# A change to a kernel

A Trainium2 kernel in raw Bass. Each change is traced through the code before it is run; then its result is given, and at the end why.

## The inputs

From the reference program:

~~~python
kernel_name = 'mk_gnn_ffn_d1_gnn_r32_45f451'
~~~

The reference program's inputs, by name, type and shape:

~~~text
x: float32 [3125, 256]
src: int32 [50000]
dst: int32 [50000]
edge_weight: float32 [50000]
L0_gnn_W1: float32 [256, 256]
L0_gnn_b1: float32 [256]
L0_gnn_W2: float32 [256, 256]
L0_gnn_b2: float32 [256]
L0_gnn_eps: float32 [1]
L0_gnn_offset: float32 [256]
L0_gnn_scale: float32 [256]
L0_ffn_Wr: float32 [256, 8]
L0_ffn_br: float32 [8]
L0_ffn_ln_g: float32 [8, 256]
L0_ffn_ln_b: float32 [8, 256]
L0_ffn_W1: float32 [8, 256, 1024]
L0_ffn_b1: float32 [8, 1024]
L0_ffn_W2: float32 [8, 1024, 256]
L0_ffn_b2: float32 [8, 256]
~~~

## The kernel

This version passes the check below. Parts that the changes do not touch are left out, as marked.

~~~python
from contextlib import ExitStack
import numpy as np
import concourse.bass as bass
from concourse import mybir
ALU = mybir.AluOpType
ACT = mybir.ActivationFunctionType
AX_X = mybir.AxisListType.X
F32 = mybir.dt.float32
F16 = mybir.dt.float16
BF16 = mybir.dt.bfloat16
I32 = mybir.dt.int32
U32 = mybir.dt.uint32
U8 = mybir.dt.uint8
P = 128
def moe_gnn_program(nc, x, src, dst, edge_weight, gW1, gb1, gW2, gb2, geps, goffset, gscale,
                    Wr, br, ln_g, ln_b, W1, b1, W2, b2, sum_d):
    N, D = x.shape
    E = src.shape[0]
    NE, _, H = W1.shape
    KC, HC = D // P, H // P
    NT = (N + P - 1) // P
    LAST = N - (NT - 1) * P
    NB = NT
    EC = (E + P - 1) // P
    EFULL = E // P
    EREST = E - EFULL * P
    CH = (80, 104, 104, EC - 288)
    NCH = len(CH)
    HB = 8
    T0 = [sum(CH[:c]) for c in range(NCH)]
    SN = [-(-(C + NB - 1) // HB) * HB for C in CH]
    SB = [sum(SN[:c]) for c in range(NCH)]
    STEPS = sum(SN)
    CMAX = max(CH) + max(CH) % 2
    assert max(SN) <= P and all(t % HB == 0 for t in T0)
    RG = 20
    RING = 32
    LEAD = 2 * HB
    SWB = 3
    LAG = 5
    SR = 2 * HB
    PACK = 4
    KOFF = (NT // 2 + 1) * P
    BIG = float(1 << 20)
    SHIFT = 14
    LOW = 11
    XSCALE = 1024.0
    KTOP = 2
    LN_EPS, GNN_EPS = 1e-5, 1e-10
    RC = KTOP * NT
    FT = (N * KTOP + NE * (P - 1)) // P
    XR = 4
    FT += -FT % XR
    WSCALE = 32.0
    WE = 2 * KC * H
    assert WE == 2 * HC * D
    LATE = (4, 5, 6, 0, 1, 2, 7, 3)
    G = 5
    assert NT % G == 0
    xl_d = nc.dram_tensor("xl_d", (N, 2 * D), F16, kind="Internal").ap()
    xn_d = nc.dram_tensor("xn_d", (N + P, D), F32, kind="Internal").ap()
    biasrow_d = nc.dram_tensor("biasrow_d", (3, D), BF16, kind="Internal").ap()
    with ExitStack() as ctx:
        def sb(name, shape, dt):
            return ctx.enter_context(nc.sbuf_tensor(name, shape, dt))
        def sem(name):
            return ctx.enter_context(nc.semaphore(name))
        bank = [ctx.enter_context(nc.psum_tensor(f"bank{i}", [P, 512], F32)) for i in range(8)]
        Wall = sb("Wall", [P, 2 * NE * WE], F16)
        RA = sb("RA", [P, (NT + 1) * D], F32)
        RB = sb("RB", [P, NT * D], F32)
# ... lines 72 to 74 left out
        def f32view(t, at, n):
            return t[:, 2 * at:2 * (at + n)].bitcast(F32)
        Wbytes = Wall[:, :].bitcast(U8)
        def weights(at, const, n):
            return Wbytes[:, bass.ds(at + 2 * const, 2 * n)].bitcast(F16)
        def w2_part(e, a, part):
            pieces = Wall[:, W2BASE + e * WE + a * 2 * H:W2BASE + e * WE + (a + 1) * 2 * H]
            return pieces.rearrange("p (c two d) -> p c two d", two=2, d=D)[:, :, part, :]
# ... lines 83 to 94 left out
        gb2_rows = f32view(Wall, at, D // 2).bitcast(BF16)[0:3, :]
# ... lines 96 to 118 left out
        PAY = 4
# ... lines 120 to 143 left out
        tile_hot = [f32view(Wall, at + k * P, P) for k in range(2, 4)]
# ... lines 145 to 147 left out
        after = f32view(Wall, at, P).bitcast(F16)[0:NB, :]
        at += P
        row_t = f32view(Wall, at, P)[0:1, :]
# ... lines 151 to 173 left out
        SWF = SWB * HB * P
        TABF = STEPS + STEPS // PACK
        REPF = P
        XEARLY = (NT * D - SWF - TABF - REPF) // D
# ... lines 178 to 194 left out
        def w2_staged(g, a):
            return late_stages[late_stage(g)][:, a * H:(a + 1) * H].rearrange("p (c d) -> p c d", d=D)
# ... lines 197 to 199 left out
        ones = sb("ones", [P, P], F32)
# ... lines 201 to 212 left out
        small = sb("small", [P, 4 * P], F32)
        exp_tab = sb("exp_tab", [1, FT // XR], I32)
        exp_row = sb("exp_row", [1, FT + XR + FT // XR], F32)
        biasT = sb("biasT", [P, P], F32)
        b1T = sb("b1T", [P, NE * HC], F32)
        gb2raw = sb("gb2raw", [P, KC], F32)
        gb2parts = sb("gb2parts", [P, 3, KC], BF16)
        b2_tab = stage[:, 0:NE * D]
        spare = sb("spare", [P, 1], F32)
        slot_tok = sb("slot_tok", [P, FT], I32)
        slot_gate = sb("slot_gate", [P, FT], F32)
        eps1 = sb("eps1", [P, 1], F32)
        Wr_sb = sb("Wr_sb", [P, KC, NE], F32)
        br_bc = sb("br_bc", [P, NE], F32)
        lnt = sb("lnt", [P, 4, NT], F32)
        rstd = sb("rstd", [P, NT], F32)
        nmr = sb("nmr", [P, NT], F32)
        mean1 = sb("mean1", [P, NT], F32)
        warm = sb("warm", [P, 1], F32)
        ends = sb("ends", [P, 1], F32)
        stats = small[:, 0:NT * 6].rearrange("p (t s) -> p t s", s=6)
        at = NT * 6
        cnt, cprev, first = (small[:, at + 32 * k:at + 32 * (k + 1)] for k in range(3))
        at += 96
        room_i, room_f = small[:, at:at + 33].bitcast(I32), small[:, at + 34:at + 67]
        at += 68
        past = small[0:32, at:at + P].bitcast(F16)
        assert at + P <= 4 * P
        rows_in = stage[:, 0:P]
        e_key, e_idx = (stage[:, (k + 1) * 400:(k + 1) * 400 + EC].bitcast(I32) for k in range(2))
        ew = stage[:, 1200:1200 + EC]
        rt = gbuf[:, :, :].rearrange("p a d -> p (a d)")
        def rslice(k, n):
            return rt[:, 200 * k:200 * k + n]
        lg = rslice(0, NT * NE).rearrange("p (t e) -> p t e", e=NE)
        eq = rslice(1, NT * NE).rearrange("p (t e) -> p t e", e=NE)
        cand = rslice(2, NT * NE).rearrange("p (t e) -> p t e", e=NE)
        topv = rslice(3, 2 * NT).rearrange("p (k t) -> p k t", k=2)
        topi = rslice(4, 2 * NT).rearrange("p (k t) -> p k t", k=2)
        r_ok = rslice(5, NT)
        r_e = rslice(6, NT)
        gate = rt[:, 900:900 + 2 * NT].rearrange("p (k t) -> p k t", k=2)
        r_oh = rt[:, 1400:1400 + NE * RC // 2].bitcast(F16)
        r_cum = rt[:, 1600:1600 + NE * RC // 2].bitcast(F16)
        r_pos = rt[:, 0:NE * RC]
        r_posf = rslice(2, RC)
        pos_hi, pos_lo, node_no = (rt[:, 450 + 50 * k:450 + 50 * k + RC] for k in range(3))
        pos_n = rslice(3, RC).bitcast(I32)
        slot_lo = RB[:, :].rearrange("p (c n) -> p c n", n=P)
        slot_hi = RA[:, 0:RC * 2 * FT].rearrange("p (c k n) -> p c k n", k=2, n=FT)
        SCH = RC // 5
# ... lines 264 to 312 left out
        xl_stored = sem("xl_stored")
        spare_zeroed = sem("spare_zeroed")
        counts_ready = sem("counts_ready")
        counts_mm = sem("counts_mm")
        ends_mm = sem("ends_mm")
        room_ready = sem("room_ready")
        past_ready = sem("past_ready")
        table_mm = sem("table_mm")
        bias_mm = sem("bias_mm")
        payload_set = sem("payload_set")
        steps_built = sem("steps_built")
        lanes_built = sem("lanes_built")
        words_built = sem("words_built")
        sort_mm = sem("sort_mm")
        recs_taken = sem("recs_taken")
        gathered = [sem(f"gathered{j}") for j in range(RING)]
        sw_built = sem("sw_built")
        agg_mm = sem("agg_mm")
        agg_added = sem("agg_added")
        staged = [sem(f"staged{k}") for k in range(2)]
        staged_late = [staged[0], sem("staged_late")]
        w_hi = sem("w_hi")
        w_done = sem("w_done")
        b1_mm = sem("b1_mm")
        mlp_in = sem("mlp_in")
        t_mm = sem("t_mm")
        t_out = sem("t_out")
        h1_mm = sem("h1_mm")
        h1_out = sem("h1_out")
        h2_mm = sem("h2_mm")
        h2_relu = sem("h2_relu")
# ... lines 344 to 360 left out
        gb2_in = sem("gb2_in")
        gb2_ready = sem("gb2_ready")
# ... lines 363 to 377 left out
        FULL = (NT - 1) * P
        STORES = 16 * 2 * (NT // G + 1)
        def agg_out(n):
            return bank[1 + n // 2 % 3][:, n % 2 * D:(n % 2 + 1) * D]
        def by_act(t):
            return t >= NT - 2 * G and t % 2 == 1
        def normalised(engine, t):
            n = sum(by_act(k) for k in range(t + 1))
            engine.wait_ge(norm_out, t + 1 - n)
            if n:
                engine.wait_ge(norm_act, n)
        DEEP = NT // 2 // 4 * 4
        def turned_in(t):
            if t < DEEP + 2:
                return t % 2, t - 2
            return t % 4, t - 4
        def groups(c):
            return (CH[c] + RG - 1) // RG
        def group_cols(c, k):
            return range(k * RG, min((k + 1) * RG, CH[c]))
        def sort_tick(c, k):
            return 1 + k * (CH[c] - 22) // CH[c + 1]
        def records_tick(c):
            return sort_tick(c, CH[c + 1] - 1) + 3
        def rank_ticks(c):
            n, whole = groups(c), CH[c - 2] if c > 1 else CH[0] - HB + 5
            gap = 3 if whole > 60 else 2
            m = gap * n
            names = ("total", "start", "base", "ends", "codes", "row", "spread", "place", "table", "take")
            ticks = (2, 4, 6, 9, 12, 15, 16, 18, 20, 23) if whole > 60 else (2, 3, 4, 5, 6, 7, 8, 9, 10, 11)
            at = dict(gap=gap, **{name: m + tick for name, tick in zip(names, ticks)})
            every = (whole - 6 - at["take"]) // n
            at.update(every=every, words=at["take"] + every * (n - 1) + 2)
            assert at["words"] <= whole - 3 and at["take"] - at["place"] <= 2 * every
            return at
        def part_of(i, first, every, n):
            k, off = divmod(i - first, every)
            return k if off == 0 and 0 <= k < n else None
        CONV = [(e, a) for e in range(NE) for a in range(2)]
        CONV_LOAD = {e: e + e // (NE - 1) for e in range(NE)}
        CONV_AT = {6 + 6 * j: j for j in range(len(CONV))}
        assert max(CONV_AT) < CH[-1]
        def late_stage(g):
            return g % 2 if g < NE - 2 else 0
        def late_staged(g):
            n = sum(late_stage(j) == late_stage(g) for j in range(g + 1))
            return n if late_stage(g) else n + sum(load % 2 == 0 for load in CONV_LOAD.values())
        late_tick = lambda j: 8 + 16 * j // 13
        LATE_AT = {late_tick(j): j for j in range(2 * (len(LATE) - 1))}
        def late_load_tick(g):
            last = [j for j in range(g) if late_stage(j) == late_stage(g)]
            return late_tick(2 * last[-1] + 1) + 1 if last else 0
        @block.sync
        def _(sp):
            sp.wait_ge(const_done, 1)
            for a, t in ((src, e_key), (dst, e_idx), (edge_weight, ew)):
                sp.dma_start(t[:, 0:EFULL], a[0:EFULL * P].rearrange("(p c) -> p c", c=EFULL)).then_inc(edges_in, 16)
            for a, t in ((src, e_key), (dst, e_idx), (edge_weight, ew)):
                sp.dma_start(t[0:EREST, EFULL:EC], a[EFULL * P:E].rearrange("(p c) -> p c", c=1)).then_inc(edges_in, 16)
            sp.wait_ge(const_done, 2)
            for g in range(NT // G):
                full = G - 1 if g == NT // G - 1 else G
                at = g * G * P
                sp.dma_start(x_in[:, G * g:G * g + full, :], x[at:at + full * P, :].rearrange("(t p) d -> p t d", p=P)
# ... lines 442 to 450 left out
            sp.dma_start(br_bc[:, :], br.partition_broadcast(P)).then_inc(small_in, 16)
            sp.dma_start(gb2raw[:, :], gb2.rearrange("(p c) -> p c", p=P)).then_inc(gb2_in, 16)
            for g in range(NT // G):
                sp.wait_ge(xl_done, G * (g + 1))
                full = G - 1 if g == NT // G - 1 else G
                at = g * G * P
                sp.dma_start(xl_d[at:at + full * P, :].rearrange("(t p) d -> p t d", p=P), x_parts[:, G * g:G * g + full, :]
                             ).then_inc(xl_stored, 16)
            sp.dma_start(xl_d[FULL:N, :], x_parts[0:LAST, NT - 1, :]).then_inc(xl_stored, 16)
            zrow = zero_h[:, :].bitcast(F32)
            for rows in (xn_d, sum_d):
                for h in range(KC):
                    sp.dma_start(rows[N:N + P, h * P:(h + 1) * P], zrow).then_inc(spare_zeroed, 16)
            sp.wait_ge(xl_stored, 16 * (NT // G + 1))
            sp.wait_ge(acc_set, NT // G)
            sp.dma_start(gw1, gW1.rearrange("(c p) n -> p c n", p=P)).then_inc(mlp_in, 16)
            sp.dma_start(gw2, gW2.rearrange("(c p) n -> p c n", p=P)).then_inc(mlp_in, 16)
            sp.dma_start(gsc_bc, gscale.partition_broadcast(P)).then_inc(mlp_in, 16)
            sp.dma_start(gof_bc, goffset.partition_broadcast(P)).then_inc(mlp_in, 16)
            sp.dma_start(x1[:, 0:XEARLY, :], x[0:XEARLY * P, :].rearrange("(t p) d -> p t d", p=P)).then_inc(x_early, 16)
            sp.wait_ge(gb2_ready, 1)
            sp.dma_start(biasrow_d.rearrange("k (p c) -> p k c", p=P), gb2parts[:, :, :]).then_inc(gb2_in, 16)
            sp.wait_ge(gb2_in, 32)
            sp.dma_start(gb2_rows, biasrow_d).then_inc(mlp_in, 16)
            sp.wait_ge(payload_set, 1)
            sp.wait_ge(bias_mm, 2)
            def load_w1(e, n):
                sp.dma_start(stages[n % 2].rearrange("p (c h) -> p c h", c=KC),
                             W1[e, :, :].rearrange("(c p) h -> p c h", p=P)).then_inc(staged[n % 2], 16)
            def load_w2(g):
                before = [j for j in range(g) if late_stage(j) == late_stage(g)]
                if late_stage(g) and not before:
                    sp.wait_ge(agg_added, STEPS)
                else:
                    sp.wait_ge(w_done, len(CONV) + (2 * (before[-1] + 1) if before else 0))
                sp.dma_start(late_stages[late_stage(g)].rearrange("p (c d) -> p c d", c=HC),
                             W2[LATE[g], :, :].rearrange("(c p) d -> p c d", p=P)).then_inc(staged_late[late_stage(g)], 16)
            for e, n in CONV_LOAD.items():
                if n == 1:
                    sp.wait_ge(recs_taken, NCH)
                if e >= 2:
                    sp.wait_ge(w_done, 2 * (e - 1) if e < NE - 1 else 2 * e)
                load_w1(e, n)
            load_w2(0)
            sp.wait_ge(x1_cleared, 1)
            sp.dma_start(x1[:, XEARLY:NT - 1, :], x[XEARLY * P:FULL, :].rearrange("(t p) d -> p t d", p=P)).then_inc(x_late, 16)
            sp.dma_start(x1[0:LAST, NT - 1, :], x[FULL:N, :]).then_inc(x_late, 16)
            def store_rows(g, rows, dst_d, ready):
                if ready is norm_out:
                    normalised(sp, G * (g + 1) - 1)
                else:
                    sp.wait_ge(ready, G * (g + 1))
                last = g == NT // G - 1
                full = G - 1 if last else G
                at = g * G * P
                sp.dma_start(dst_d[at:at + full * P, :].rearrange("(t p) d -> p t d", p=P),
                             rows[:, G * g:G * g + full, :]).then_inc(rows_stored, 16)
                if last:
                    sp.dma_start(dst_d[FULL:N, :], rows[0:LAST, NT - 1, :]).then_inc(rows_stored, 16)
            for n in range(NT + 3 * G):
                for g in range(1, len(LATE)):
                    if n == late_load_tick(g):
                        load_w2(g)
                if n >= 2 * G - 1 and (n + 1) % G == 0 and (n + 1) // G - 2 < NT // G:
                    store_rows((n + 1) // G - 2, x1, sum_d, x1_done)
                if n >= 2 * G + 2 and (n - 2) % G == 0 and (n - 2) // G - 2 < NT // G:
                    store_rows((n - 2) // G - 2, xn, xn_d, norm_out)
            sp.wait_ge(w_done, len(CONV) + 2 * len(LATE))
# ... lines 519 to 522 left out
        def _(pool):
            steps = [0]
            def link(ins):
                steps[0] += 1
                ins.then_inc(pool_step, 1)
                pool.wait_ge(pool_step, steps[0])
# ... lines 529 to 570 left out
            link(pool.tensor_copy(rep, iota_i[:, 0:2 * P].rearrange("p (n c) -> p n c", c=2)))
            pool.memset(lane_h[:, EC:], 0.0)
            link(pool.memset(step_h[:, EC:], 0.0))
            pool.nop().then_inc(const_done, 1)
            link(pool.tensor_copy(own_rep, own_h.rearrange("p (b a) -> p b a", a=1).to_broadcast([N2, NB, RG])))
            link(pool.tensor_copy(blk_rep, iota_h[:, 0:NB].rearrange("p (b a) -> p b a", a=1).to_broadcast([P, NB, RG])))
            pool.nop().then_inc(const_done, 1)
            for n in range(NT + 1):
                if n < NT:
                    pool.wait_ge(hi_rows, n + 1)
                    pool.tensor_scalar(x_in[:, n, :], x_in[:, n, :], rstd[:, n:n + 1], nmr[:, n:n + 1], ALU.mult, ALU.add
                                       ).then_inc(xl_rows, 1)
                if n:
                    pool.wait_ge(xl_rows, n)
                    pool.tensor_tensor(x_parts[:, n - 1, D:2 * D], x_in[:, n - 1, :], x_parts[:, n - 1, 0:D], ALU.subtract
                                       ).then_inc(xl_done, 1)
            pool.memset(RA[:, :], 0.0).then_inc(acc_zeroed, 1)
            pool.wait_ge(xl_stored, 16 * (NT // G + 1))
            for c in range(NCH):
                pool.wait_ge(recs_taken, c + 1)
                for t in range(T0[c], T0[c] + CH[c]):
                    if t >= RING:
                        of = max(k for k in range(NCH) if T0[k] <= t - RING)
                        k = t - RING - T0[of]
                        pool.wait_ge(agg_mm, SB[of] + (SN[of] if k == CH[of] - 1 else k + NB))
                    pool.indirect_dma_start(
                        out=ring[:, t % RING * 2 * D:(t % RING + 1) * 2 * D], out_offset=None, in_=xl_d,
                        in_offset=bass.IndirectOffsetOnAxis(ap=rec_i[:, t:t + 1].bitcast(U32), axis=0),
                    ).then_inc(gathered[t % RING], 16)
            def shift(g):
                rows = x1[:, G * g:G * (g + 1), :]
                pool.tensor_tensor(rows, rows, gof_bc.rearrange("p (a d) -> p a d", a=1).to_broadcast([P, G, D]),
                                   ALU.add).then_inc(x_shift, 1)
            pool.wait_ge(mlp_in, 80)
            pool.wait_ge(x_early, 16)
            pool.wait_ge(agg_added, STEPS)
            for t in range(NT):
                pool.tensor_tensor(acc[:, t, :], acc[:, t, :], acc_odd[:, t * D:(t + 1) * D], ALU.add).then_inc(acc_sum, 1)
                if t >= 2 * G - 1 and (t + 1) % G == 0:
                    g = (t + 1) // G - 2
                    if g == XEARLY // G:
# ... lines 612 to 627 left out
            def node_rows(t):
                return bass.IndirectOffsetOnAxis(ap=slot_tok[:, t:t + 1].bitcast(U32), axis=0)
            def gather(t):
                pool.indirect_dma_start(out=xs[t % XR], out_offset=None, in_=xn_d, in_offset=node_rows(t)
                                        ).then_inc(xs_in[t % XR], 16)
# ... lines 633 to 647 left out
        def _(pe):
# ... lines 649 to 656 left out
            def column_counts(c, k):
                pe.wait_ge(oh_built, sum(groups(j) for j in range(c)) + k + 1)
                for t in group_cols(c, k):
                    m = mm(ranks[0:NB, t:t + 1], e_oh[c % 2][:, :, t], one_h[:, 0:1], start=True, stop=True)
                m.then_inc(col_counts, 1)
            def starts_of_blocks(c):
                pe.wait_ge(totals_ready, c + 1)
                mm(ranks[0:NB, 160:161], above[0:NB, 0:NB], incl[:, CH[c] - 1:CH[c]], start=True, stop=True).then_inc(block_starts, 1)
            def ends_of_pairs(c):
                pe.wait_ge(pairs_ready, c + 1)
                mm(ranks[0:NB, 164:165], upto[0:NB, 0:NB], pairs_n, start=True, stop=True).then_inc(pair_ends, 1)
            def row_of_codes(c):
                pe.wait_ge(codes_ready, c + 1)
                mm(ranks[0:1, 192:192 + SN[c]], down_h, sel[:, 0:SN[c]], start=True, stop=True)
                mm(ranks[0:1, 320:320 + SN[c]], delta_h, sel[:, 0:SN[c]], start=True, stop=True)
                mm(ranks[0:SN[c], 450:451], sel[:, 0:SN[c]], delta_h, start=True, stop=True).then_inc(code_row, 1)
            def places(c, k):
                n = sum(groups(j) for j in range(c)) + k
                cols = group_cols(c, k)
                w = len(cols) * NB
                pe.wait_ge(spread_built, n + 1)
                if n >= 2:
                    pe.wait_ge(place_taken, n - 1)
                o = bank[4 + n % 2][:, 0:w].rearrange("p (b t) -> p b t", b=NB)
                mm(o, above_big[:, :], e_oh[c % 2][:, :, cols[0]:cols[-1] + 1], start=True, stop=False)
                mm(o, unit_h, spread_d[n % 3][:, :, 0:len(cols)], start=False, stop=True).then_inc(place_mm, 1)
            def rank_part(c, i):
                at = rank_ticks(c)
# ... lines 685 to 695 left out
                    places(c, k)
            def sort_step(c, k):
                n, s = T0[c] + k, (T0[c] + k) % SR
                if n % HB == 0:
                    pe.wait_ge(lanes_built, n // HB + 1)
                pe.wait_ge(words_built, n + 1)
                if c and k == 0:
                    pe.wait_ge(idx_out, c)
                mm(bank[0][:, 0:PAY * SN[c]], lo_hot[:, n // HB % 2, n % HB // 2, :, n % 2],
                   hi_word[:, s, 0:2 * SN[c]].bitcast(F16), start=k == 0, stop=k == CH[c] - 1).then_inc(sort_mm, 1)
            def turn_indices(c):
                pe.wait_ge(idx_out, c + 1)
                nc.tensor.transpose(misc[0:SN[c], 0:P], idx_s[:, 0:SN[c]], ident[:, :]).then_inc(idx_turned, 1)
            def indices_by_tile(c):
                pe.wait_ge(idx_back, c + 1)
                mm(misc[:, P:P + CH[c]], idx_t[0:SN[c], :], tile_hot[c % 2][0:SN[c], 0:CH[c]], start=True, stop=True).then_inc(idx_mm, 1)
            words = {}
            def ring_slot(c, i):
                h, k = divmod(SB[c] + i, PACK)
                if k == 0:
                    if i == 0:
                        pe.wait_ge(steps_ready, c + 1)
                    words[h] = nc.s_assert_within(pe.value_load(slot_tab[0:1, h:h + 1]), min_val=0, max_val=RING ** PACK - 1,
                                                  skip_runtime_bounds_check_because="a word holds PACK slots of the ring")
                return (words[h] // RING ** k) % RING * (2 * D)
            def agg_step(c, i):
                n = SB[c] + i
                at = pe.snap(ring_slot(c, i))
                pe.wait_ge(sw_built, n + 1)
                if n % 2 == 0 and n >= 6:
                    pe.wait_ge(agg_added, n - 4)
                if i < CH[c]:
                    t = T0[c] + i
                    pe.wait_ge(gathered[t % RING], 16 * (t // RING + 1))
                o = agg_out(n)
                high, low = (Sw[:, n // HB % SWB, k, n % HB // 2, :, n % 2] for k in range(2))
                mm(o, high, ring[:, bass.ds(at, D)], start=True, stop=False)
                mm(o, low, ring[:, bass.ds(at, D)], start=False, stop=False)
                mm(o, high, ring[:, bass.ds(at + D, D)], start=False, stop=True).then_inc(agg_mm, 1)
            def ln_b_product(j):
                e, a = CONV[j]
                load = CONV_LOAD[e]
                pe.wait_ge(staged[load % 2], 16 * (load // 2 + 1))
                if j:
                    pe.wait_ge(w_done, j)
                for hc in range(HC // 2):
                    for kc in range(KC):
                        w = kc * H + (HC // 2 * a + hc) * P
                        m = mm(misc[:, hc:hc + 1], stages[load % 2][:, w:w + P],
                               biasT[:, 80 + KC * e + kc:81 + KC * e + kc], start=kc == 0, stop=kc == KC - 1)
                m.then_inc(b1_mm, 1)
# ... lines 747 to 749 left out
            pe.wait_ge(w_peak, 1)
            mm(misc[0:1, 0:P], w_max[:, 0:1], ident[:, :], start=True, stop=True).then_inc(w_rows, 1)
            ends_of_pairs(0)
            pe.wait_ge(w_tops, 1)
            mm(misc[:, 200:201], ones[0:1, :], w_top, start=True, stop=True).then_inc(scale_mm, 1)
            row_of_codes(0)
            pe.wait_ge(const_done, 4)
# ... lines 757 to 759 left out
            pe.wait_ge(scale_ready, 1)
            nc.tensor.transpose(misc[:, 0:P], rows_in, ident[:, :]).then_inc(bias_mm, 1)
            for i in range(CH[0]):
                sort_step(0, i)
# ... lines 764 to 768 left out
            for c in range(NCH):
                k = 0
                for i in range(SN[c]):
# ... lines 772 to 782 left out
                    if c + 1 == NCH and i + 1 in CONV_AT:
                        ln_b_product(CONV_AT[i + 1])
            pe.wait_ge(agg_added, STEPS)
            pe.wait_ge(mlp_in, 80)
            for n in range(-2, NT + 2 * G + 4):
                t = n + 2
# ... lines 789 to 835 left out
            mm(misc[:, 32:32 + NE], ones[:, :], cnt[:, 0:NE], start=True, stop=True)
            mm(misc[0:NE, 64:65], cnt[:, 0:NE], ones[:, 0:1], start=True, stop=True).then_inc(counts_mm, 1)
            pe.wait_ge(room_ready, 1)
            mm(misc[0:NE, 96:97], upto[0:NE, 0:NE], room_f[0:NE, 32:33], start=True, stop=True).then_inc(ends_mm, 1)
            pe.wait_ge(past_ready, 1)
            mm(misc[0:1, 128:128 + FT], one_h32[0:NE, :], past[0:NE, 0:FT], start=True, stop=True).then_inc(table_mm, 1)
            for c in range(RC):
                if c % 2 == 0:
# ... lines 844 to 850 left out
            def turn(t, q, n):
                pe.wait_ge(xs_in[q], 16 * n)
                pe.wait_ge(fx_split, t + 1)
                for kc in range(KC):
                    m = nc.tensor.transpose(bank[6 + q % 2][:, kc * P:kc * P + P], xs[q][:, kc * P:kc * P + P], ident[:, :])
                m.then_inc(ft_mm, 1)
            def experts(group):
                word = pe.value_load(exp_tab[0:1, bass.ds(group, 1)], min_val=0, max_val=NE ** (XR + 2) - 1)
                return [(word // NE ** k) % NE for k in range(XR + 2)]
# ... lines 860 to 886 left out
            def up(t, q, ex):
                e = pe.snap(ex * (2 * WE))
                for hc in range(HC):
                    up_part(t, q, e, hc)
            def down(t, q, ex):
                e = pe.snap(ex * (2 * WE))
                for hc in range(HC):
                    down_part(t, q, e, hc)
            def up_and_down(tu, qu, exu, td, qd, exd):
                eu = pe.snap(exu * (2 * WE))
                ed = pe.snap(exd * (2 * WE))
                for hc in range(HC):
                    up_part(tu, qu, eu, hc)
                    down_part(td, qd, ed, hc)
# ... lines 901 to 923 left out
        def _(act):
            act.nop().then_inc(gelu_done, 4)
            def root(nth, lo, hi):
                act.wait_ge(var_ready, nth)
                act.activation(rstd[:, lo:hi], lnt[:, 2, lo:hi], ACT.Sqrt).then_inc(root_done, 1)
            passed = lambda t: x_parts[:, t, 0:D].bitcast(BF16)
            for t in range(NT):
                if t % G == 0:
                    act.wait_ge(x_group[t // G], 32 if t // G == NT // G - 1 else 16)
                last = act.activation(passed(t), x_in[:, t, :], ACT.Copy, accum_out=lnt[:, 3, t:t + 1])
            last.then_inc(sums_done, 1)
# ... lines 935 to 950 left out
            def words(n):
                act.wait_ge(steps_built, n // HB + 1)
                S = SN[max(c for c in range(NCH) if T0[c] <= n)]
                for k in range(2):
                    last = act.activation(hi_word[:, n % SR, k * S:(k + 1) * S], hi_hot[:, n // HB % 2, n % HB // 2, 0:S, n % 2],
                                          ACT.Copy, scale=pay[k][:, n:n + 1])
                last.then_inc(words_built, 1)
            def sw_low(n):
                act.wait_ge(sw_hi, n // HB + 1)
                high, low = (Sw[:, n // HB % SWB, k, n % HB // 2, :, n % 2] for k in range(2))
                act.activation(low, high, ACT.Copy,
                               scale=rec_r[:, n:n + 1]).then_inc(sw_built, 1)
# ... lines 963 to 977 left out
            def w1_high(e, a, load):
                act.wait_ge(staged[load % 2], 16 * (load // 2 + 1))
                if e == NE - 1:
                    assert load % 2 == 0
                    act.wait_ge(w_done, 2 * e)
                act.activation(Wall[:, e * WE + a * H:e * WE + (a + 1) * H], stages[load % 2][:, a * H:(a + 1) * H], ACT.Copy,
                               scale=biasT[:, 64 + KC * e + a:65 + KC * e + a]).then_inc(w_hi, 1)
            def w2_high(g, a):
                act.wait_ge(staged_late[late_stage(g)], 16 * late_staged(g))
                act.activation(w2_part(LATE[g], a, 0), w2_staged(g, a), ACT.Copy, scale=WSCALE).then_inc(w_hi, 1)
            act.wait_ge(g_scaled, 1)
            act.wait_ge(recs_taken, NCH)
            for i in range(SN[-1]):
                if SB[-1] + i + LEAD < STEPS:
# ... lines 992 to 995 left out
            def late(j):
                e = LATE[j // 2]
                if e == 0 and j % 2 == 0:
                    act.wait_ge(acc_sum, NT)
                if e == NE - 1 and j % 2 == 0:
                    act.wait_ge(w_done, len(CONV) + j)
                w2_high(j // 2, j % 2)
            act.wait_ge(agg_added, STEPS)
            for n in range(-2, NT + 2 * G + 4):
                t = n + 2
# ... lines 1006 to 1058 left out
            def x_high(t, q):
                act.wait_ge(ft_mm, 2 + t + 1)
                act.wait_ge(up_mm, 2 * t + 2)
                act.activation(xhi[q], bank[6 + q][:, 0:D], ACT.Copy).then_inc(fx_hi, 1)
            def expert_word(group):
                return act.value_load(exp_tab[0:1, bass.ds(group, 1)], min_val=0, max_val=NE ** (XR + 2) - 1)
            def gelu(t, q, word, k):
                e = act.snap((word // NE ** k) % NE * HC)
                act.wait_ge(h_split, t + 1)
                for hb in range(2):
                    act.wait_ge(up_mm, 4 + 2 * t + hb + 1)
                    for hc in range(HC // 2 * hb, HC // 2 * (hb + 1)):
                        m = act.activation(h32[q][:, hc * P:hc * P + P], bank[2 * q + hb][:, (hc % 4) * P:(hc % 4) * P + P],
                                           ACT.Gelu, bias=b1T[:, bass.ds(e + hc, 1)], scale=1.0 / WSCALE)
                    m.then_inc(gelu_done, 1)
            def y_scale(t, q):
                act.wait_ge(y_out, 2 + t + 1)
                act.activation(ysb[q], ysb[q], ACT.Copy, scale=slot_gate[:, bass.ds(t, 1)]).then_inc(y_scaled, 1)
# ... lines 1077 to 1097 left out
        def _(dve):
            steps = [0]
            def link(ins):
                steps[0] += 1
                ins.then_inc(dve_step, 1)
                dve.wait_ge(dve_step, steps[0])
# ... lines 1104 to 1112 left out
            def column_hots(c, k):
                cols = group_cols(c, k)
                n, c0 = len(cols), T0[c] + k * RG
                number = blk_rep[:, :, 0:n] if c else iota_h[:, 0:NB].rearrange("p (b a) -> p b a", a=1).to_broadcast([P, NB, n])
                dve.tensor_tensor(e_oh[c % 2][:, :, cols[0]:cols[-1] + 1], number,
                                  blk_h[:, c0:c0 + n].rearrange("p (a t) -> p a t", a=1).to_broadcast([P, NB, n]),
                                  ALU.is_equal).then_inc(oh_built, 1)
            def totals(c):
                C = CH[c]
                dve.wait_ge(col_counts, sum(groups(j) for j in range(c + 1)))
                link(dve.tensor_tensor_scan(incl[:, 0:C], ones[0:NB, 0:C], ranks[0:NB, 0:C], 0.0, ALU.mult, ALU.add))
                dve.nop().then_inc(totals_ready, 1)
            def bases(c):
                C = CH[c]
# ... lines 1127 to 1140 left out
            def codes(c):
                C, S = CH[c], SN[c]
# ... lines 1143 to 1157 left out
            def step_table(c):
                C, S = CH[c], SN[c]
# ... lines 1160 to 1176 left out
            def spread(c, k):
                cols = group_cols(c, k)
                n, w = sum(groups(j) for j in range(c)) + k, len(cols)
                if n >= 3:
                    dve.wait_ge(place_mm, n - 2)
                own = own_rep[:, :, 0:w] if c else own_h.rearrange("p (b a) -> p b a", a=1).to_broadcast([N2, NB, w])
                dve.tensor_tensor(spread_d[n % 3][:, :, 0:w], own,
                                  base_h[:, cols[0]:cols[-1] + 1].rearrange("p (a t) -> p a t", a=1).to_broadcast([N2, NB, w]),
                                  ALU.mult).then_inc(spread_built, 1)
            def take_places(c, k):
                cols = group_cols(c, k)
                n, w = sum(groups(j) for j in range(c)) + k, len(cols)
                dve.wait_ge(place_mm, n + 1)
                dve.tensor_reduce(pos_f[:, cols[0]:cols[-1] + 1], bank[4 + n % 2][:, 0:w * NB].rearrange("p (b t) -> p t b", b=NB),
                                  AX_X, ALU.max).then_inc(place_taken, 1)
            def lanes(c):
                C, c0 = CH[c], T0[c]
                dve.wait_ge(place_taken, sum(groups(j) for j in range(c + 1)))
                link(dve.tensor_scalar(pos_i[:, 0:C], pos_f[:, 0:C], -BIG, None, ALU.add))
                link(dve.tensor_scalar(pos_j[:, 0:C], pos_i[:, 0:C], P - 1, None, ALU.bitwise_and))
                link(dve.tensor_scalar(lane_h[:, c0:c0 + C], pos_j[:, 0:C], float(P), None, ALU.add))
                link(dve.tensor_scalar(pos_j[:, 0:C], pos_i[:, 0:C], 7, P - 1, ALU.arith_shift_right, ALU.bitwise_and))
                link(dve.tensor_scalar(pos_i[:, 0:C], pos_i[:, 0:C], SHIFT, None, ALU.arith_shift_right))
                link(dve.scalar_tensor_tensor(out=step_h[:, c0:c0 + C], in0=pos_j[:, 0:C], scalar=float(P), in1=pos_i[:, 0:C],
                                              op0=ALU.add, op1=ALU.add))
# ... lines 1202 to 1222 left out
            def moments(lo, hi):
                m0, v0, m1, v1 = (stats[:, lo:hi, k] for k in (1, 2, 4, 5))
                mean, dev, var = (lnt[:, k, lo:hi] for k in range(3))
                link(dve.tensor_tensor(mean, m0, m1, ALU.add))
                link(dve.tensor_tensor(dev, m0, m1, ALU.subtract))
                link(dve.tensor_tensor(var, v0, v1, ALU.add))
                link(dve.scalar_tensor_tensor(out=dev, in0=dev, scalar=0.25, in1=dev, op0=ALU.mult, op1=ALU.mult))
                link(dve.scalar_tensor_tensor(out=var, in0=var, scalar=1.0 / D, in1=dev, op0=ALU.mult, op1=ALU.add))
            def refine(r_, v_, tmp):
                link(dve.reciprocal(r_, r_))
                link(dve.tensor_tensor(tmp, r_, r_, ALU.mult))
                link(dve.scalar_tensor_tensor(out=tmp, in0=tmp, scalar=-0.5, in1=v_, op0=ALU.mult, op1=ALU.mult))
                link(dve.scalar_tensor_tensor(out=r_, in0=tmp, scalar=1.5, in1=r_, op0=ALU.add, op1=ALU.mult))
            def coefficients(nth, lo, hi):
                dve.wait_ge(root_done, nth)
                refine(rstd[:, lo:hi], lnt[:, 2, lo:hi], lnt[:, 1, lo:hi])
                link(dve.scalar_tensor_tensor(out=nmr[:, lo:hi], in0=lnt[:, 0, lo:hi], scalar=-0.5, in1=rstd[:, lo:hi],
                                              op0=ALU.mult, op1=ALU.mult))
            for k in range(groups(0)):
                column_hots(0, k)
            def node_and_index(at):
                link(dve.tensor_scalar(blk_i[:, at], e_key[:, at], P - 1, None, ALU.bitwise_and))
                dve.tensor_scalar(pay_h[0][:, at, 1], blk_i[:, at], float(P), None, ALU.add)
                link(dve.tensor_scalar(off_zero[:, at], e_idx[:, at], float(KOFF), float(P), ALU.is_ge, ALU.mult))
                dve.scalar_tensor_tensor(out=pay_h[1][:, at, 1], in0=e_idx[:, at], scalar=-float(KOFF), in1=off_zero[:, at],
                                         op0=ALU.add, op1=ALU.add)
            def weight_halves(at):
                link(dve.tensor_scalar(w_s[:, at], ew[:, at], w_scale[:, 0:1], None, ALU.mult))
                link(dve.tensor_copy(pay_h[0][:, at, 0], w_s[:, at]))
                link(dve.tensor_tensor(pay_h[1][:, at, 0], w_s[:, at], pay_h[0][:, at, 0], ALU.subtract))
# ... lines 1253 to 1278 left out
            def variances():
                dve.wait_ge(squares_done, 1)
                link(dve.tensor_scalar(lnt[:, 2, :], lnt[:, 1, :], 1.0 / D, LN_EPS, ALU.mult, ALU.add))
                dve.nop().then_inc(var_ready, 1)
            def scale_and_shift():
                dve.wait_ge(root_done, 1)
                refine(rstd[:, :], lnt[:, 2, :], lnt[:, 1, :])
                link(dve.tensor_scalar(rstd[:, :], rstd[:, :], XSCALE, None, ALU.mult))
                link(dve.tensor_tensor(nmr[:, :], lnt[:, 0, :], rstd[:, :], ALU.mult))
                dve.nop().then_inc(ln_ready, 1)
# ... lines 1289 to 1297 left out
            def sort_batch(j, w):
                n, s = j * HB, j % 2
                c = max(k for k in range(NCH) if T0[k] <= n)
                h = (w + 1) // 2
                number = lambda rows: rep[:, 0:rows, :].rearrange("p (a n) c -> p a n c", a=1).to_broadcast([P, h, rows, 2])
                along = lambda a, rows: (a[:, n:n + 2 * h].rearrange("p (h a c) -> p h a c", a=1, c=2)
                                         .to_broadcast([P, h, rows, 2]))
                if j >= 2:
                    dve.wait_ge(sort_mm, n - HB)
                dve.tensor_tensor(hi_hot[:, s, 0:h, 0:SN[c], :], number(SN[c]), along(step_h, SN[c]), ALU.is_equal
                                  ).then_inc(steps_built, 1)
                dve.tensor_tensor(lo_hot[:, s, 0:h, :, :], number(P), along(lane_h, P), ALU.is_equal).then_inc(lanes_built, 1)
            def records(c):
                S, at = SN[c], slice(SB[c], SB[c] + SN[c])
                dve.wait_ge(sort_mm, T0[c] + CH[c])
                sorted_halves = bank[0][:, 0:PAY * S].rearrange("p (k n two) -> p k n two", k=2, two=2)
                node, high, index, low = (sorted_halves[:, k, :, 1 - h] for k in range(2) for h in range(2))
# ... lines 1315 to 1322 left out
                                              op0=ALU.is_equal, op1=ALU.add))
                link(dve.reciprocal(rec_r[:, at], rec_r[:, at]))
                link(dve.tensor_tensor(rec_r[:, at], rec_r[:, at], step_f[:, 0:S], ALU.mult))
            def indices_back(c):
                dve.wait_ge(idx_turned, c + 1)
                dve.wait_ge(steps_ready, c + 1)
                link(dve.tensor_copy(idx_t[0:SN[c], :], bank[7][0:SN[c], 0:P]))
                dve.nop().then_inc(idx_back, 1)
            def indices(c):
                C, c0 = CH[c], T0[c]
                dve.wait_ge(idx_mm, c + 1)
                link(dve.tensor_scalar(step_f[:, 0:C], bank[7][:, P:P + C], 0.0, -float(P), ALU.is_gt, ALU.mult))
                link(dve.scalar_tensor_tensor(out=rec_i[:, c0:c0 + C], in0=bank[7][:, P:P + C], scalar=float(KOFF), in1=step_f[:, 0:C],
                                              op0=ALU.add, op1=ALU.add))
                dve.nop().then_inc(recs_taken, 1)
            dve.wait_ge(const_done, 5)
            sort_batch(0, HB)
            for n in range(CH[0]):
                if n % HB == 0 and n + HB < CH[0]:
                    sort_batch(n // HB + 1, HB)
                if n == 0:
                    step_table(0)
                if n == HB:
                    node_and_index(rest)
                    weight_halves(rest)
                    dve.nop().then_inc(payload_set, 1)
                    dve.wait_ge(const_done, 6)
                if n >= HB:
                    rank_part(1, n - HB)
            records(0)
            indices_back(0)
# ... lines 1354 to 1359 left out
            def sw_batch(j):
                n, s = j * HB, j % SWB
                number = rep.rearrange("p (a n) c -> p a n c", a=1).to_broadcast([P, HB // 2, P, 2])
                along = lambda a: (a[:, n:n + HB].rearrange("p (h a c) -> p h a c", a=1, c=2)
                                   .to_broadcast([P, HB // 2, P, 2]))
                if j >= SWB:
                    dve.wait_ge(agg_mm, (j - SWB + 1) * HB)
                high = Sw[:, s, 0, :, :, :]
                link(dve.tensor_tensor(high, number, along(rec_key), ALU.is_equal))
                dve.tensor_tensor(high, high, along(rec_w), ALU.mult).then_inc(sw_hi, 1)
            def rows_of(n):
                return nc.s_assert_within(dve.value_load(blk_tab[0:1, n:n + 1]), min_val=0, max_val=NB * D,
                                          skip_runtime_bounds_check_because="a step's block is one of NB or the one after them")
            def agg_add(n, at):
                if n % 2 == 0:
                    dve.wait_ge(agg_mm, n + 2)
                if n >= 2:
                    dve.wait_ge(agg_added, n - 1)
                a = (acc_odd if n % 2 else RA)[:, bass.ds(at, D)]
                dve.tensor_tensor(a, a, agg_out(n), ALU.add).then_inc(agg_added, 1)
            def w1_low(j):
                e, a = CONV[j]
                dve.wait_ge(w_hi, j + 1)
                dve.scalar_tensor_tensor(out=Wall[:, e * WE + (KC + a) * H:e * WE + (KC + a + 1) * H],
                                         in0=stages[CONV_LOAD[e] % 2][:, a * H:(a + 1) * H], scalar=biasT[:, 64 + KC * e + a:65 + KC * e + a],
                                         in1=Wall[:, e * WE + a * H:e * WE + (a + 1) * H],
                                         op0=ALU.mult, op1=ALU.subtract)
                dve.wait_ge(b1_mm, 2 * e + a + 1)
                at = e * HC + a * (HC // 2)
                dve.tensor_tensor(b1T[:, at:at + HC // 2], biasT[:, at:at + HC // 2],
                                  bank[7][:, 0:HC // 2], ALU.add).then_inc(w_done, 1)
            def w2_low(g, a):
                e = LATE[g]
                dve.wait_ge(w_hi, len(CONV) + 2 * g + a + 1)
                dve.scalar_tensor_tensor(out=w2_part(e, a, 1), in0=w2_staged(g, a), scalar=WSCALE, in1=w2_part(e, a, 0),
                                         op0=ALU.mult, op1=ALU.subtract).then_inc(w_done, 1)
            def late(j):
                w2_low(j // 2, j % 2)
# ... lines 1398 to 1403 left out
            for c in range(NCH):
# ... lines 1405 to 1424 left out
                if c == 0:
                    dve.wait_ge(gb2_in, 16)
                    for part in range(3):
                        link(dve.tensor_copy(gb2parts[:, part, :], gb2raw[:, :]))
                        if part < 2:
                            link(dve.tensor_tensor(gb2raw[:, :], gb2raw[:, :], gb2parts[:, part, :], ALU.subtract))
                    dve.nop().then_inc(gb2_ready, 1)
                    dve.wait_ge(bias_mm, 2)
                    link(dve.tensor_scalar(biasT[:, 64:80], biasT[:, 64:80], WSCALE, None, ALU.mult))
                    dve.nop().then_inc(g_scaled, 1)
            dve.wait_ge(agg_mm, STEPS)
            link(dve.memset(x1[:, NT - 1, :], 0.0))
            dve.nop().then_inc(x1_cleared, 1)
            dve.wait_ge(mlp_in, 80)
            nstat = 0
            def row_stats(rows, t):
                dve.bn_stats(stats[:, t, :], rows[:, t, :]).then_inc(stats_done, 1)
# ... lines 1442 to 1484 left out
            link(dve.tensor_tensor(lnt[:, 1, :], lnt[:, 1, :], lnt[:, 3, :], ALU.mult))
            def place(nth, B, T, oh, cum, work, S, pos, table, misc=bank[7]):
                flat = oh.rearrange("p b t -> p (b t)")
                cflat = cum.rearrange("p b t -> p (b t)")
# ... lines 1489 to 1577 left out
            def x_low(t, q):
                dve.wait_ge(fx_hi, t + 1)
                dve.wait_ge(up_mm, 2 * t + 2)
                dve.tensor_tensor(xlo[q], bank[6 + q][:, 0:D], xhi[q], ALU.subtract).then_inc(fx_split, 1)
            def h_parts(t, q):
                dve.wait_ge(gelu_done, 4 + 2 * t + 2)
                dve.wait_ge(down_mm, t + 1)
                dve.tensor_copy(hhi[q], h32[q]).then_inc(hhi_done, 1)
                dve.wait_ge(hhi_done, t + 1)
                dve.tensor_tensor(hlo[q], h32[q], hhi[q], ALU.subtract).then_inc(h_split, 1)
            def expert_word(group):
                return dve.value_load(exp_tab[0:1, bass.ds(group, 1)], min_val=0, max_val=NE ** (XR + 2) - 1)
            def y_rows(t, q, word, k):
                b = dve.snap((word // NE ** k) % NE * D)
                dve.wait_ge(down_mm, 2 + t + 1)
                dve.wait_ge(y_free, t + 1)
                dve.scalar_tensor_tensor(out=ysb[q], in0=b2_tab[:, bass.ds(b, D)], scalar=WSCALE, in1=bank[4 + q][:, D:2 * D],
                                         op0=ALU.mult, op1=ALU.add).then_inc(y_half, 1)
                dve.wait_ge(y_half, t + 1)
                dve.tensor_tensor(ysb[q], ysb[q], bank[4 + q][:, 0:D], ALU.add).then_inc(y_out, 1)
# ... lines 1598 to 1616 left out
_OUT = ((3125, 256), "float32")
_SPARE = 128
def kernel(**inputs):
# ... lines 1620 to 1624 left out
    for name, a in inputs.items():
        a = np.ascontiguousarray(a)
        arrays[f"in_{name}"] = a
        args.append(nc.dram_tensor(f"in_{name}", a.shape, mybir.dt.from_np(a.dtype), kind="ExternalInput").ap())
    out = nc.dram_tensor("out_dram", (_OUT[0][0] + _SPARE, _OUT[0][1]), F32, kind="ExternalOutput").ap()
# ... lines 1630 to 1633 left out
~~~

## The check

Each version is built for the chip and then run in the instruction-level simulator with its race detector on. The run must end, and the outputs must be finite and agree with the reference within bounds. A version can fail by a data race, a semaphore race, a deadlock, NaN or inf, wrong values, a read of memory that it has not written, or a refusal by the build. The simulator fills memory that was never written with NaN and refuses most reads of bytes that still belong to an earlier tile.

## Change 1, to the kernel above

~~~diff
--- before.py
+++ after.py
@@ -238,6 +238,7 @@
         at += 68
         past = small[0:32, at:at + P].bitcast(F16)
         assert at + P <= 4 * P
+        last_tab = small[0:1, 0:EC].bitcast(I32)
         rows_in = stage[:, 0:P]
         e_key, e_idx = (stage[:, (k + 1) * 400:(k + 1) * 400 + EC].bitcast(I32) for k in range(2))
         ew = stage[:, 1200:1200 + EC]
@@ -325,6 +326,8 @@
         words_built = sem("words_built")
         sort_mm = sem("sort_mm")
         recs_taken = sem("recs_taken")
+        last_steps = sem("last_steps")
+        tile_free = sem("tile_free")
         gathered = [sem(f"gathered{j}") for j in range(RING)]
         sw_built = sem("sw_built")
         agg_mm = sem("agg_mm")
@@ -417,6 +420,8 @@
         CONV_LOAD = {e: e + e // (NE - 1) for e in range(NE)}
         CONV_AT = {6 + 6 * j: j for j in range(len(CONV))}
         assert max(CONV_AT) < CH[-1]
+        def w1_tile(e):
+            return (0, T0[-1] - 8)[e] if e < 2 else T0[-1] + 10 * e - 9
         def late_stage(g):
             return g % 2 if g < NE - 2 else 0
         def late_staged(g):
@@ -485,12 +490,29 @@
                     sp.wait_ge(w_done, len(CONV) + (2 * (before[-1] + 1) if before else 0))
                 sp.dma_start(late_stages[late_stage(g)].rearrange("p (c d) -> p c d", c=HC),
                              W2[LATE[g], :, :].rearrange("(c p) d -> p c d", p=P)).then_inc(staged_late[late_stage(g)], 16)
-            for e, n in CONV_LOAD.items():
+            def next_w1(e, n):
                 if n == 1:
                     sp.wait_ge(recs_taken, NCH)
                 if e >= 2:
                     sp.wait_ge(w_done, 2 * (e - 1) if e < NE - 1 else 2 * e)
                 load_w1(e, n)
+            def release(c, k):
+                if k == 0:
+                    sp.wait_ge(last_steps, c + 1)
+                if k == CH[c] - 1:
+                    sp.wait_ge(agg_mm, SB[c] + SN[c])
+                else:
+                    t = T0[c] + k
+                    sp.wait_ge(agg_mm, sp.value_load(last_tab[0:1, t:t + 1], min_val=1, max_val=STEPS))
+                sp.sem_inc(tile_free, 1)
+            loads = list(CONV_LOAD.items())
+            for c in range(NCH):
+                for k in range(CH[c] if c + 1 < NCH else CH[c] - RING):
+                    if loads and T0[c] + k >= w1_tile(loads[0][0]):
+                        next_w1(*loads.pop(0))
+                    release(c, k)
+            for e, n in loads:
+                next_w1(e, n)
             load_w2(0)
             sp.wait_ge(x1_cleared, 1)
             sp.dma_start(x1[:, XEARLY:NT - 1, :], x[XEARLY * P:FULL, :].rearrange("(t p) d -> p t d", p=P)).then_inc(x_late, 16)
@@ -590,9 +612,7 @@
                 pool.wait_ge(recs_taken, c + 1)
                 for t in range(T0[c], T0[c] + CH[c]):
                     if t >= RING:
-                        of = max(k for k in range(NCH) if T0[k] <= t - RING)
-                        k = t - RING - T0[of]
-                        pool.wait_ge(agg_mm, SB[of] + (SN[of] if k == CH[of] - 1 else k + NB))
+                        pool.wait_ge(tile_free, t - RING + 1)
                     pool.indirect_dma_start(
                         out=ring[:, t % RING * 2 * D:(t % RING + 1) * 2 * D], out_offset=None, in_=xl_d,
                         in_offset=bass.IndirectOffsetOnAxis(ap=rec_i[:, t:t + 1].bitcast(U32), axis=0),
@@ -708,6 +728,7 @@
                 nc.tensor.transpose(misc[0:SN[c], 0:P], idx_s[:, 0:SN[c]], ident[:, :]).then_inc(idx_turned, 1)
             def indices_by_tile(c):
                 pe.wait_ge(idx_back, c + 1)
+                mm(misc[0:1, 256:256 + CH[c]], ones[0:SN[c], 0:1], tile_hot[c % 2][0:SN[c], 0:CH[c]], start=True, stop=True)
                 mm(misc[:, P:P + CH[c]], idx_t[0:SN[c], :], tile_hot[c % 2][0:SN[c], 0:CH[c]], start=True, stop=True).then_inc(idx_mm, 1)
             words = {}
             def ring_slot(c, i):
@@ -1335,6 +1356,9 @@
                 link(dve.scalar_tensor_tensor(out=rec_i[:, c0:c0 + C], in0=bank[7][:, P:P + C], scalar=float(KOFF), in1=step_f[:, 0:C],
                                               op0=ALU.add, op1=ALU.add))
                 dve.nop().then_inc(recs_taken, 1)
+                link(dve.tensor_tensor_scan(row_t[:, 0:C], ones[0:1, 0:C], bank[7][0:1, 256:256 + C], float(SB[c]), ALU.mult, ALU.add))
+                link(dve.tensor_copy(last_tab[:, c0:c0 + C], row_t[:, 0:C]))
+                dve.nop().then_inc(last_steps, 1)
             dve.wait_ge(const_done, 5)
             sort_batch(0, HB)
             for n in range(CH[0]):
~~~

### Trace

1. The diff, hunk by hunk.
 - `last_tab = small[0:1, 0:EC].bitcast(I32)`: a new name over partition 0 of `small`.
 - Two semaphores, `last_steps` and `tile_free`.
 - `w1_tile(e)`: a tile number per expert, 0, T0[3]-8 = 280, then 288+10e-9.
 - SP: the W1 loads become `next_w1`. `release(c, k)` waits on `last_steps` and `agg_mm` and increments `tile_free`; a loop over tiles mixes the two.
 - Pool: the `agg_mm` wait before a gather becomes `pool.wait_ge(tile_free, t - RING + 1)`.
 - PE: one more matmul into `misc[0:1, 256:256+CH[c]]`.
 - DVE: in `indices`, a scan of `bank[7]` into `row_t`, a copy to `last_tab`, and an increment of `last_steps`.

2. Numbers. D = 256, NT = NB = 25, NE = 8 and HC = 8. CH = (80, 104, 104, EC-288) and T0 = 0, 80, 184, 288. SN[0] = 80+24 = 104, already a multiple of 8. SN[1] = SN[2] = 128, so SB = 0, 104, 232, 360. RING = 32. `stage` gives e_key 400 columns, so EC fits there, and `small` has 512 columns.

3. Does the new matmul count the right thing? `ranks[0:SN[c], 450:451]` and the row at 320 both come from `sel` and `delta_h`, so a step's tile number has one source in row and column form. The lines that build `tile_hot` are left out. Its use with `idx_t` needs a one for every step of a tile, since a tile's lanes are spread over its steps. A column sum is then the tile's step count, and the scan from SB[c] gives the `agg_mm` value after its last step. This is consistent, as far as printed.

4. PSUM. Columns 256 to 359 lie above the index columns 128 to 231, within the 512 of bank 7. Both matmuls set start and stop, so clearing the bank's bits harms no open group. The increment sits on the second matmul, and the Trainium skill's TensorE page states that matmuls complete in program order, so `idx_mm` covers both. DVE reads the row after `dve.wait_ge(idx_mm, c + 1)`.

5. `last_tab` bytes. `stats` and `cnt` share them. The later `stats` writes come after `dve.wait_ge(agg_mm, STEPS)`. That count needs all gathers, which need all EC-32 increments of `tile_free`, each after its own `value_load`. Total releases are 80+104+104+(CH[3]-32) = EC-32, exactly what the last gather asks for. The counts match.

6. Can the interleaved W1 loads stop the ring? At tile 280 SP waits `recs_taken` 4. Tiles to 279 are released, so gathers to 311 may go, past all of chunk 2. For e = 2, the load precedes `release(3, 11)`, and gathers reach k = 42, while `w_done` 2 needs the products at ticks 6 and 12. For e = 7, gathers reach k = 92 and `w_done` 14 needs tick 84. In the other direction, `ln_b_product(4)` near step 29 needs load 2, which waits for the last step of k = 10. With evenly spread blocks that is about 14 steps; only a strongly skewed input would exceed 29. No certain trouble here.

7. When does SP reach its first `release`? Its queue is sequential. Before the load section it runs these lines, all unchanged:
 - `sp.wait_ge(gb2_ready, 1)`
 - `sp.wait_ge(gb2_in, 32)`
 - `sp.wait_ge(payload_set, 1)`
 - `sp.wait_ge(bias_mm, 2)`
 Only then come `load_w1(0, 0)` and `release(0, 0)`. So the first `tile_free` increment depends on `gb2_ready`.

8. Who increments `gb2_ready`? DVE does, with `dve.nop().then_inc(gb2_ready, 1)` under `if c == 0:` in `for c in range(NCH):`. This block ends the body of the chunk loop: next, one level out, is `dve.wait_ge(agg_mm, STEPS)`. The lines between the `for` and the `if` are left out. The per-chunk DVE work, `agg_add` and `sw_batch` among it, has to stand there, because the printed code after the loop contains no additions and expects them all to be issued. DVE therefore reaches `gb2_ready` only after handling chunk 0's steps, up to 104 of them.

9. What do those steps need? `agg_add(n)` with n even waits `agg_mm` n+2. PE's `agg_step(0, i)` with i < 80 waits `gathered[t % RING]` at 16*(t//32+1).
 - i = 0: gathered[0] at 16, gather 0, no `tile_free` wait.
 - i = 31: gathered[31] at 16, gather 31, still free.
 - i = 32: gathered[0] at 32, which needs gather 32, and Pool first waits `tile_free` >= 1.
 - i = 79: would need `tile_free` >= 48.

10. The cycle. Pool at t = 32 waits for SP's first `sem_inc(tile_free, 1)`. SP stands at `sp.wait_ge(gb2_ready, 1)`. DVE comes to that increment only after chunk 0's additions; `agg_add(32)` waits `agg_mm` 34. PE stands at step 32 with `agg_mm` at 32, waiting for gather 32. Each waits for the next.

11. Could something else break it? A small lag of the additions would not suffice: chunk 0 has 104 steps and only 32 can run. `sw_batch(7)` also waits `agg_mm` 40. In the old text Pool waited `agg_mm` >= 25 for gather 32, an increment made by PE itself. SP was outside the loop, so its late arrival at the W1 loads cost nothing. Neither `tile_free` nor `gb2_ready` has another printed source.

12. Weighing. The table, bank, byte and total counts hold; the load spacing depends on data but looks adequate. The cycle of step 10 involves no timing and closes at gather 32 of chunk 0, before any output. The one unseen part is the inner DVE loop, whose position is fixed by the lines around it. The forecast is a hang.

Verdict before the run: it deadlocks (chance of passing: 6 in 100).

### Result

The version deadlocked.

~~~text
DeadlockException: Deadlock detected!
simulate(): machine quiescent with 17 timeline(s) still parked — deadlock:
  core 0 I-21806: parked on SemWait { wait: SyncWait { sync_type: semaphore, id: 163, ant_name: Some("steps_built"), wait_mode: sem_ge_imm, wait_value: Some(19), wait_reg: None }, receive_overhead_ns: 8 }
  core 0 I-25290: parked on SemWait { wait: SyncWait { sync_type: semaphore, id: 203, ant_name: Some("agg_mm"), wait_mode: sem_ge_imm, wait_value: Some(34), wait_reg: None }, receive_overhead_ns: 11 }
  core 0 I-31595: parked on SemWait { wait: SyncWait { sync_type: semaphore, id: 170, ant_name: Some("gathered0"), wait_mode: sem_ge_imm, wait_value: Some(32), wait_reg: None }, receive_overhead_ns: 12 }
[cut]
~~~

## Trying a fix

Steps 7 to 10 found this fault. The printed lines park `agg_add(32)` at `agg_mm` 34 and PE's step 32 at `gathered0` 32; the rest is cut. SP must release chunk 0 before `gb2_ready`; moving only the releases leaves later buffer writes behind that fence.

~~~diff
--- before.py
+++ after.py
@@ -474,4 +474,15 @@
             sp.dma_start(gof_bc, goffset.partition_broadcast(P)).then_inc(mlp_in, 16)
             sp.dma_start(x1[:, 0:XEARLY, :], x[0:XEARLY * P, :].rearrange("(t p) d -> p t d", p=P)).then_inc(x_early, 16)
+            def release(c, k):
+                if k == 0:
+                    sp.wait_ge(last_steps, c + 1)
+                if k == CH[c] - 1:
+                    sp.wait_ge(agg_mm, SB[c] + SN[c])
+                else:
+                    t = T0[c] + k
+                    sp.wait_ge(agg_mm, sp.value_load(last_tab[0:1, t:t + 1], min_val=1, max_val=STEPS))
+                sp.sem_inc(tile_free, 1)
+            for k in range(CH[0]):
+                release(0, k)
             sp.wait_ge(gb2_ready, 1)
             sp.dma_start(biasrow_d.rearrange("k (p c) -> p k c", p=P), gb2parts[:, :, :]).then_inc(gb2_in, 16)
@@ -497,15 +508,6 @@
                     sp.wait_ge(w_done, 2 * (e - 1) if e < NE - 1 else 2 * e)
                 load_w1(e, n)
-            def release(c, k):
-                if k == 0:
-                    sp.wait_ge(last_steps, c + 1)
-                if k == CH[c] - 1:
-                    sp.wait_ge(agg_mm, SB[c] + SN[c])
-                else:
-                    t = T0[c] + k
-                    sp.wait_ge(agg_mm, sp.value_load(last_tab[0:1, t:t + 1], min_val=1, max_val=STEPS))
-                sp.sem_inc(tile_free, 1)
             loads = list(CONV_LOAD.items())
-            for c in range(NCH):
+            for c in range(1, NCH):
                 for k in range(CH[c] if c + 1 < NCH else CH[c] - RING):
                     if loads and T0[c] + k >= w1_tile(loads[0][0]):
~~~

The 80 early releases let gathers reach tile 111, past chunk 0, so DVE can finish its additions and raise `gb2_ready`. The total stays EC-32, and expert 0's load still follows the `payload_set` and `bias_mm` waits, now before tile 80's release. A hidden lookahead beyond tile 111 or a skewed last chunk could still stop the ring; a race in the left-out uses of `row_t` or `small` remains possible. A pass is more likely than not. Chance of passing: 77 in 100.

The patched version passed the check.

The run confirms the cure in the simulator; the patched version was not run on a chip. "SP must release chunk 0" is too strong: its gathers, up to tile 79, need 48 releases. "The rest is cut" overlooks a printed wait, `steps_built` 19. Expert 0's load gives up its place at tile 0, which `gb2_ready` already held behind chunk 0's additions. Skewed blocks in the last chunk are tested only as far as the tested input has them. The printed messages do not show SP or Pool: that SP stood at `gb2_ready` and Pool at `tile_free` rests on the code and on the cure.

## Why change 1 failed

An engine runs its waits in program order, so a release placed after a wait cannot help to satisfy it. The Trainium skill's architecture page gives each engine its own instruction stream, joined to the others only by semaphores, so a chip would hang too (not run). Before the change Pool waited directly on `agg_mm` at 25, an increment of PE, which SP's late arrival could not hold up.

The trace in hindsight. The decisive steps were 7 to 10. One clause of step 5 is false: not every release has its own `value_load`, since `release` at `k == CH[c] - 1`, the last tile of chunks 0, 1 and 2, waits on the constant `SB[c] + SN[c]`. The step's conclusion stands, because the releases that do read `last_tab` still come before the last gathers. Step 8 placed the additions in left-out lines by inference, which the result and the patched version's pass support. Step 12 is wrong to call the inner DVE loop the one unseen part, since the calls of `agg_step` in PE's loop are left out too; the forecast does not suffer, because the result shows PE parked at step 32. Step 3 assumed the unprinted contents of `tile_hot`, and step 6 judged block skew by an even spread; the patched version keeps both mechanisms, so its pass supports them for the tested input only.

To carry over. When an engine is made to release ring slots for another, list every wait that precedes each release in its own stream, and check that none needs progress beyond the slots already free at that point; before the first release these are 32 gathers here.
